# A change to a kernel

A Trainium2 kernel in raw Bass. Each change is traced through the code before it is run; then its result is given, and at the end why.

## The inputs

The reference program's inputs, by name, type and shape:

~~~text
L0_attn_x: float32 [4, 1024, 128]
L0_attn_Wqkv_w: float32 [384, 128]
L0_attn_Wqkv_b: float32 [384]
L0_attn_gn_w: float32 [128]
L0_attn_gn_b: float32 [128]
L0_attn_out_w: float32 [128, 128]
L0_attn_out_b: float32 [128]
L0_ffn_router_w: float32 [16, 128]
L0_ffn_bias: float32 [16]
L0_ffn_gate_w: float32 [16, 128, 128]
L0_ffn_up_w: float32 [16, 128, 128]
L0_ffn_down_w: float32 [16, 128, 128]
L0_ffn_sh_gate_w: float32 [128, 256]
L0_ffn_sh_up_w: float32 [128, 256]
L0_ffn_sh_down_w: float32 [256, 128]
~~~

## The kernel

This version passes the check below. Parts that the changes do not touch are left out, as marked.

~~~python
from contextlib import ExitStack
import concourse.bass as bass
from concourse import mybir
F32 = mybir.dt.float32
F32R = mybir.dt.float32r
U32 = mybir.dt.uint32
ALU = mybir.AluOpType
ACT = mybir.ActivationFunctionType
AX = mybir.AxisListType
P = 128
HEAD = 4
EPS = 1e-5
# ... lines 13 to 15 left out
SHARED = 2
BLOCK = 512
TILES = BLOCK // P
NEAR_ZERO = 2.0 ** -24
def macaron_kernel(nc, x, Wqkv_w, Wqkv_b, gn_w, gn_b, out_w, out_b, router_w, bias,
                   gate_w, up_w, down_w, sh_gate_w, sh_up_w, sh_down_w, out):
    BATCH, SEQ, D = x.shape
    E = router_w.shape[0]
    UNITS = SHARED + E
    PAIR = 2 * UNITS
    BT = SEQ // P
    NBLK = BATCH * SEQ // BLOCK
    STEPS = 2 * NBLK
# ... lines 29 to 39 stand in the diff
    ctx = ExitStack()
    with ctx:
        def sb(name, shape, dt=F32):
            return ctx.enter_context(nc.sbuf_tensor(name, shape, dt))
        def pb(name):
            return ctx.enter_context(nc.psum_tensor(name, [P, 512], F32))
        def sem(name):
            return ctx.enter_context(nc.semaphore(name))
        X = sb("X", [P, BATCH * BT, P])
        W_in = sb("W_in", [P, UNITS, 3, P])
        W_hi = sb("W_hi", [P, UNITS, 3, P], F32R)
        W_lo = sb("W_lo", [P, UNITS, 3, P], F32R)
# ... lines 52 to 68 stand in the diff
        sil = sb("sil", [P, TILES, E])
        rcl = sb("rcl", [P, TILES, E])
        score = sb("score", [P, TILES, E])
        sel = sb("sel", [P, TILES, E])
# ... lines 73 to 94 left out
        ident = sb("ident", [P, P])
        half = sb("half", [P, BT])
        before = sb("before", [P, TILES, GROUPS, GROUPS])
# ... lines 98 to 100 left out
        R_in = sb("R_in", [E, P])
        RT_hi = sb("RT_hi", [P, E], F32R)
        RT_lo = sb("RT_lo", [P, E], F32R)
        ebias = sb("ebias", [P, TILES, E])
        Wq = sb("Wq", [P, P + 1])
        Wk_in = sb("Wk_in", [P, P])
        Wv_in = sb("Wv_in", [P, P])
        Wo_in = sb("Wo_in", [P, P])
# ... lines 109 to 111 left out
        bk = sb("bk", [P, 1])
        bvb = sb("bvb", [P, P])
        bob = sb("bob", [P, P])
        gw = sb("gw", [P, 1])
# ... lines 116 to 124 stand in the diff
        s_row = sb("s_row", [P, P])
        nmu = sb("nmu", [P, 1])
        P1 = sb("P1", [P, P])
# ... lines 128 to 143 left out
        gms = sb("gms", [P, 1])
        gsh = sb("gsh", [P, 1])
# ... lines 146 to 150 left out
        gateP = [pb("gateP0"), pb("gateP1")]
        upP = [pb("upP0"), pb("upP1")]
        yP = pb("yP")
        prepP = pb("prepP")
        backP = pb("backP")
        attP = pb("attP")
# ... lines 157 to 168 stand in the diff
        xt_done, xt_hi_ready, xt_lo_ready = sem("xt_done"), sem("xt_hi_ready"), sem("xt_lo_ready")
        logits_done, silu_route, route_seq = sem("logits_done"), sem("silu_route"), sem("route_seq")
        norm_seq = sem("norm_seq")
        z_ready, row_added = sem("z_ready"), sem("row_added")
        ct_done, ct_ready, ct_stored = sem("ct_done"), sem("ct_ready"), sem("ct_stored")
        cb_in = [sem(f"cb_in{i}") for i in range(E // ESEM)]
        stored = sem("stored")
        att_seq = sem("att_seq")
# ... lines 177 to 189 stand in the diff
            sp.dma_start(W_in[:, 0:SHARED, 2, :],
                         sh_down_w.rearrange("(s f) d -> f s d", s=SHARED)).then_inc(w_in[0], 16)
            for g in range(E // ESEM):
                for i, w in enumerate((gate_w, up_w, down_w)):
                    sp.dma_start(W_in[:, SHARED + g * ESEM:SHARED + (g + 1) * ESEM, i, :],
                                 w[g * ESEM:(g + 1) * ESEM].rearrange("e k m -> k e m")
                                 ).then_inc(w_in[1 + g], 16)
                if g == 0:
                    sp.dma_start(X[:, TILES:BT, :], x_v[0][:, TILES:BT, :]).then_inc(x_rest, 16)
            for b in range(1, BATCH):
                sp.dma_start(X[:, b * BT:(b + 1) * BT, :], x_v[b]).then_inc(x_rest, 16)
            def spread_weights(t, first):
                sp.wait_ge(ct_ready, t + 1)
                sp.dma_start(combT[bass.ds(t, 1)].rearrange("o e n -> (o e) n"),
                             CT[:, :]).then_inc(ct_stored, 16)
# ... lines 205 to 211 stand in the diff
            def store(t):
                sp.wait_ge(x_updated, t + 1)
                blk = t - NBLK
                dst = out_v[bass.ds(blk // 2, 1), bass.ds(blk % 2, 1)]
                sp.dma_start(dst.rearrange("b h p j d -> (b h p) j d"),
                             X[:, bass.ds(blk * TILES, TILES), :]).then_inc(stored, 16)
            spread_weights(0, True)
            with sp.Fori(1, NBLK + 1) as t:
                spread_weights(t, False)
            with sp.Fori(NBLK + 1, STEPS) as t:
                spread_weights(t, False)
                store(t - 1)
            store(STEPS - 1)
# ... lines 225 to 249 stand in the diff
            pool.memset(Gc[:, :], 0.0).then_inc(const_seq, 1)
            pool.iota(enum[:, :, :, :], pattern=[[0, TILES], [1, E], [0, TOP_K]], base=0,
                      channel_multiplier=0, allow_small_or_imprecise_dtypes=True).then_inc(const_seq, 1)
            pool.wait_ge(const_seq, 9)
            pool.affine_select(out=before[:, :, :, :], in_=before[:, :, :, :], compare_op=ALU.is_ge,
                               fill=0.0, base=-1, pattern=[[0, TILES], [1, GROUPS], [-1, GROUPS]],
                               channel_multiplier=0).then_inc(const_seq, 1)
            heads = blk1[:, :].rearrange("p (h c) -> p h c", c=HEAD)
            pool.affine_select(out=heads, in_=heads, compare_op=ALU.is_ge, fill=0.0, base=0,
                               pattern=[[-HEAD, P // HEAD], [0, HEAD]],
                               channel_multiplier=1).then_inc(const_seq, 1)
            pool.wait_ge(const_seq, 11)
# ... lines 262 to 297 stand in the diff
            with pool.Fori(ATT0, ATT1) as p:
                pair(p, False, True, False)
            with pool.Fori(ATT1, LAST) as p:
                pair(p, False, False, False)
            pair(LAST, False, False, True)
        @block.tensor
        def _(pe):
            def product(dst, hi_w, lo_w, hi_x, lo_x, start, stop):
                pe.matmul(dst, hi_w, hi_x, start=start, stop=False)
                pe.matmul(dst, lo_w, hi_x, start=False, stop=False)
                return pe.matmul(dst, hi_w, lo_x, start=False, stop=stop)
            def down(n, u, t):
                w = u % UNITS
# ... lines 311 to 318 stand in the diff
                    mm = pe.transpose(backP[:, j * P:(j + 1) * P], YT[:, j * P:(j + 1) * P], ident[:, :])
                mm.then_inc(y_back, 1)
            def transpose_next(t):
                pe.wait_ge(xn_ready, t + 1)
                for j in range(TILES):
                    mm = pe.transpose(prepP[:, j * P:(j + 1) * P], XN[:, j, :], ident[:, :])
                mm.then_inc(xt_done, 1)
            def logits(t, q):
                pe.wait_ge(xt_lo_ready, t + 1)
                for j in range(TILES):
                    hi, lo = XT_hi[:, q, j * P:(j + 1) * P], XT_lo[:, q, j * P:(j + 1) * P]
                    mm = product(prepP[:, j * E:(j + 1) * E], hi, lo, RT_hi[:, :], RT_lo[:, :], True, True)
                mm.then_inc(logits_done, 1)
            def transpose_weights(t):
                pe.wait_ge(route_seq, ROUTE_OPS * (t + 1))
                for j in range(TILES):
                    mm = pe.transpose(prepP[0:E, j * P:(j + 1) * P], comb[:, j, :], ident[:, :])
                mm.then_inc(ct_done, 1)
            def attention_stage(u, b):
                v = ATT_OPS * b
# ... lines 339 to 345 stand in the diff
                        mm = pe.transpose(attP[:, j * P:(j + 1) * P], XA[:, g * TILES + j, 0:P], ident[:, :])
                    mm.then_inc(att_pe, 1)
                if u == 16:
                    pe.wait_ge(att_act, 6 * b + 2)
                    for j in range(BT):
                        mm = pe.matmul(attP[:, 0:P + 1], XA[:, j, 0:P], XA[:, j, :],
                                       start=(j == 0), stop=(j == BT - 1))
# ... lines 353 to 368 stand in the diff
                if u == 24:
# ... lines 370 to 391 stand in the diff
                        mm = pe.matmul(attP[:, j * P:(j + 1) * P], XAT[:, g * TILES + j, :], Bm[:, :],
                                       start=True, stop=True)
                    mm.then_inc(att_pe, 1)
            def pair(p, first, attention, last):
                n, t0 = PAIR * p, 2 * p
                for u in range(PAIR + (LAG if last else 0)):
                    w, s = u % UNITS, u // UNITS
                    if u < PAIR:
                        if first and u < UNITS:
# ... lines 401 to 415 stand in the diff
                        if w == 7:
                            logits(t0 + s + 1, (s + 1) % 2)
                        if w == 16:
# ... lines 419 to 433 stand in the diff
            with pe.Fori(ATT1, LAST) as p:
                pair(p, False, False, False)
            pair(LAST, False, False, True)
            transpose_back(STEPS - 1)
        @block.scalar
        def _(act):
            def split_high(unit):
                if unit == 0:
                    act.wait_ge(w_in[0], 48)
                if unit >= SHARED and (unit - SHARED) % ESEM == 0:
                    act.wait_ge(w_in[1 + (unit - SHARED) // ESEM], 48)
                act.copy(W_hi[:, unit, :, :], W_in[:, unit, :, :]).then_inc(w_hi_done, 1)
# ... lines 446 to 451 stand in the diff
            def route_silu(t):
                act.wait_ge(route_seq, ROUTE_OPS * t + 3)
                act.activation(sil[:, :, :], lg[:, :, :], ACT.Silu).then_inc(silu_route, 1)
            def copy_weights(t):
                act.wait_ge(ct_done, t + 1)
                if not (isinstance(t, int) and t == 0):
# ... lines 458 to 463 stand in the diff
                    act.copy(XAT[:, g * TILES:(g + 1) * TILES, :], attP[:, :]).then_inc(att_act, 1)
                if u == 17:
                    act.wait_ge(att_pe, 12 * b + 3)
                    act.copy(GS[:, :], attP[:, 0:P + 1]).then_inc(att_act, 1)
                if u == 23:
                    act.wait_ge(att_pe, 12 * b + 6)
                    act.copy(AT[:, :], attP[:, 0:P + 1]).then_inc(att_act, 1)
                    act.copy(Am[:, :], attP[:, 2 * P:3 * P]).then_inc(att_act, 1)
                if u == 30:
                    act.wait_ge(att_pe, 12 * b + 10)
                    act.copy(Bm[:, :], attP[:, 0:P]).then_inc(att_act, 1)
            def pair(p, first, attention, last):
                n, t0 = PAIR * p, 2 * p
                for u in range(PAIR + (LAG + 1 if last else 0)):
                    w, s = u % UNITS, u // UNITS
                    if w == LAG and not (first and s == 0):
                        copy_y(t0 + s - 1)
                    if u < PAIR:
                        act.wait_ge(gate_done, n + u + 1)
                        if not (first and u < 2):
                            act.wait_ge(mul_done, n + u - 1)
                        act.activation(S[:, u % 2, :], gateP[u % 2][:, :], ACT.Silu).then_inc(silu_done, 1)
                    if first and u + LAG < UNITS:
                        split_high(u + LAG)
                    if u <= PAIR and not (first and u == 0):
                        v = u - 1
# ... lines 490 to 500 stand in the diff
                            route_silu(t0 + s + 1)
                        if w == 17:
# ... lines 503 to 518 stand in the diff
            with act.Fori(ATT1, LAST) as p:
                pair(p, False, False, False)
# ... lines 521 to 533 stand in the diff
                dve.wait_ge(seq, base + 3)
                dve.tensor_tensor(var_out, tmp[:, 3, :], tmp[:, 4, :], ALU.add).then_inc(seq, 1)
            def stats(t, blk):
                for j in range(TILES):
# ... lines 538 to 551 stand in the diff
                                  ALU.subtract).then_inc(xt_lo_ready, 1)
            G16 = TILES * GROUPS
            def route(t, part):
                base = ROUTE_OPS * t
                sel4 = sel[:, :, :].rearrange("p t (g i) -> p (t g) i", i=PER_GROUP)
                if part == 0:
                    dve.wait_ge(logits_done, t + 1)
                    flat = prepP[:, 0:TILES * E]
# ... lines 560 to 618 left out
                if part == 5:
                    for j in range(TILES):
                        ins = dve.max(top8[:, j, :], masked[:, j, :])
                    ins.then_inc(route_seq, 1)
                if part == 6:
                    for j in range(TILES):
                        ins = dve.max_index(idx8[:, j, :], top8[:, j, :], masked[:, j, :])
# ... lines 626 to 646 left out
            def residual(t, blk):
                dve.wait_ge(y_back, t + 1)
                xb = X[:, bass.ds(blk * TILES, TILES), :].rearrange("p j d -> p (j d)")
                dve.scalar_tensor_tensor(xb, backP[:, :], 0.5, xb, ALU.mult,
                                         ALU.add).then_inc(x_updated, 1)
            def attention_stage(u, b):
                v = ATT_OPS * b
                if 6 < u <= 9 or u == 10:
# ... lines 655 to 657 left out
                    for j in (j0, j0 + 1):
                        ins = dve.bn_stats(ast[:, j, :], X[:, bass.ds(b * BT + j, 1), :]
# ... lines 660 to 675 stand in the diff
                                      ALU.mult).then_inc(att_seq, 1)
                    dve.tensor_scalar(Gc[:, P:P + 1], GS[:, P:P + 1], 1.0 / SEQ, None, ALU.mult)
                    dve.tensor_scalar(nmu[:, :], GS[:, P:P + 1], -1.0 / SEQ / SEQ, None, ALU.mult)
# ... lines 679 to 685 stand in the diff
                                             ALU.mult, ALU.add).then_inc(att_seq, 1)
                    dve.scalar_tensor_tensor(Gc[:, 0:P], attP[:, 2 * P:3 * P], nmu[:, :], Gn[:, :],
                                             ALU.mult, ALU.add).then_inc(att_seq, 1)
                if u == 21:
# ... lines 690 to 696 stand in the diff
                    dve.wait_ge(att_act, 6 * b + 5)
                    dve.tensor_tensor(quad[:, :], attP[:, 0:P], AT[:, 0:P], ALU.mult).then_inc(att_seq, 1)
# ... lines 699 to 711 stand in the diff
                    dve.wait_ge(att_pe, 12 * b + 9)
# ... lines 713 to 726 stand in the diff
                    dve.tensor_scalar(zb[:, :], ones[:, :], z1[:, :], None, ALU.mult).then_inc(att_seq, 1)
                if u == 30:
                    dve.wait_ge(att_pe, 12 * b + 10)
                    dve.wait_ge(att_act, 6 * b + 6)
                    dve.tensor_tensor(brow[:, :], attP[:, P:2 * P], bob[:, :], ALU.add).then_inc(att_seq, 1)
# ... lines 732 to 738 stand in the diff
                    g = (u - 32) // 2
                    xb = X[:, bass.ds(b * BT + g * TILES, TILES), :].rearrange("p j d -> p (j d)")
# ... lines 741 to 782 stand in the diff
                            route(t, w - 8)
                    if attention:
# ... lines 785 to 798 stand in the diff
                route(0, part)
            pair(0, True, False, False)
            with dve.Fori(ATT0, ATT1) as p:
                pair(p, False, True, False)
# ... lines 803 to 808 stand in the diff
        "L0_ffn_up_w", "L0_ffn_down_w", "L0_ffn_sh_gate_w", "L0_ffn_sh_up_w", "L0_ffn_sh_down_w"]
_OUTS = [((4, 1024, 128), "float32")]
# ... lines 811 to 828 left out
~~~

## The check

Each version is built for the chip and then run in the instruction-level simulator with its race detector on. The run must end, and the outputs must be finite and agree with the reference within bounds. A version can fail by a data race, a semaphore race, a deadlock, NaN or inf, wrong values, a read of memory that it has not written, or a refusal by the build. The simulator fills memory that was never written with NaN and refuses most reads of bytes that still belong to an earlier tile. The race detector takes semaphore waits and drains, with what follows from them, as order. Queue order serves between TensorE's matmuls and transposes, except in the row-tile case below; on another engine it does not order a compute instruction's write after an earlier compute instruction's read, whatever the distance. It also counts as data races, when nothing orders them, two engines on one PSUM bank and 32-partition quadrant, reads included; two matmuls from different row tiles of one tiling mode into one bank and quadrant; and two Pool instructions in which different Q7 cores both read or both write the same 16 partitions, the cores being counted from each operand's start partition. A wait on an engine's compute instruction covers its earlier compute instructions. Most reads of SBUF or PSUM bytes last written under another tensor's name are refused, padding included.

## Change 1, to the kernel above

~~~diff
--- before.py
+++ after.py
@@ -29,11 +29,15 @@
     PAIRS = STEPS // 2
     LAST = PAIRS - 1
     ATT0, ATT1 = 1, BATCH + 1
-    LAG = 3
+    LAG = 4
+    SUS = 3
+    SLOTS = 4
+    POOL_WEIGHTED = (9, 11, 13, 15)
     ESEM = 4
     ROUTE_OPS = 27
+    IDENT_AT = 4
     CONSTS = 12
-    ATT_OPS = 21
+    ATT_OPS = 20
     assert D == P and BT * P == SEQ and NBLK == 2 * BATCH and E == GROUPS * PER_GROUP
     x_v = x.rearrange("b (p j) d -> b p j d", j=BT)
     out_v = out.rearrange("b (p h j) d -> b h p j d", h=2, j=TILES)
@@ -52,17 +56,18 @@
         XT_hi = sb("XT_hi", [P, 2, BLOCK], F32R)
         XT_lo = sb("XT_lo", [P, 2, BLOCK], F32R)
         S = sb("S", [P, 2, BLOCK])
-        SU = sb("SU", [P, 2, BLOCK])
-        A = sb("A", [P, 3, BLOCK])
-        A_hi = sb("A_hi", [P, 3, BLOCK], F32R)
-        A_lo = sb("A_lo", [P, 3, BLOCK], F32R)
+        SU = sb("SU", [P, SUS, BLOCK])
+        A = sb("A", [P, SLOTS, BLOCK])
+        A_hi = sb("A_hi", [P, SLOTS, BLOCK], F32R)
+        A_lo = sb("A_lo", [P, SLOTS, BLOCK], F32R)
         CB = sb("CB", [P, E, BLOCK])
         YT = sb("YT", [P, BLOCK])
         bst = sb("bst", [P, TILES, 6])
         parts = sb("parts", [P, 5, TILES])
-        mean = sb("mean", [P, TILES])
+        nmean = sb("nmean", [P, TILES])
         vareps = sb("vareps", [P, TILES])
         rstd = sb("rstd", [P, TILES])
+        shift = sb("shift", [P, TILES])
         XN = sb("XN", [P, TILES, P])
         lg = sb("lg", [P, TILES, E])
         near = sb("near", [P, TILES, E])
@@ -116,9 +121,10 @@
         gb = sb("gb", [P, 1])
         ast = sb("ast", [P, BT, 6])
         aparts = sb("aparts", [P, 5, BT])
-        amean = sb("amean", [P, BT])
+        anmean = sb("anmean", [P, BT])
         avar = sb("avar", [P, BT])
         arstd = sb("arstd", [P, BT])
+        ashift = sb("ashift", [P, BT])
         XA = sb("XA", [P, BT, P + 1])
         XAT = sb("XAT", [P, BT, P])
         GS = sb("GS", [P, P + 1])
@@ -157,12 +163,13 @@
         combT = nc.dram_tensor("combT", [STEPS, E, BLOCK], F32, kind="Internal").ap()
         x_first, x_rest = sem("x_first"), sem("x_rest")
         w_in = [sem(f"w_in{i}") for i in range(1 + E // ESEM)]
-        small_in = sem("small_in")
+        router_in, small_in = sem("router_in"), sem("small_in")
         const_seq = sem("const_seq")
         w_hi_done, w_lo_done = sem("w_hi_done"), sem("w_lo_done")
         setup_psum, setup_sb = sem("setup_psum"), sem("setup_sb")
         gate_done, up_done, down_done = sem("gate_done"), sem("up_done"), sem("down_done")
-        silu_done, mul_done, weighted = sem("silu_done"), sem("mul_done"), sem("weighted")
+        silu_done, mul_done = sem("silu_done"), sem("mul_done")
+        weighted, pool_weighted = sem("weighted"), sem("pool_weighted")
         high_done, low_done = sem("high_done"), sem("low_done")
         y_copied, y_back, x_updated = sem("y_copied"), sem("y_back"), sem("x_updated")
         stats_seq, rstd_ready, xn_ready = sem("stats_seq"), sem("rstd_ready"), sem("xn_ready")
@@ -177,13 +184,21 @@
         att_pow = sem("att_pow")
         att_pe = sem("att_pe")
         att_act = sem("att_act")
+        xa_ready = sem("xa_ready")
         attended = sem("attended")
         block = ctx.enter_context(nc.Block())
-        def mod(p, m):
-            return p % m
+        VE = E - len(POOL_WEIGHTED)
+        POOLED = len(POOL_WEIGHTED)
+        def weighted_by(step, w):
+            if w in POOL_WEIGHTED:
+                return pool_weighted, POOLED * step + POOL_WEIGHTED.index(w) + 1
+            return weighted, VE * step + sum(v not in POOL_WEIGHTED for v in range(SHARED, w + 1))
         @block.sync
         def _(sp):
             sp.dma_start(X[:, 0:TILES, :], x_v[0][:, 0:TILES, :]).then_inc(x_first, 16)
+            sp.dma_start(R_in[:, :], router_w).then_inc(router_in, 16)
+            sp.dma_start(ebias[:, :, :], bias.unsqueeze(0).unsqueeze(0).broadcast_to([P, TILES, E])
+                         ).then_inc(router_in, 16)
             for i, w in enumerate((sh_gate_w, sh_up_w)):
                 sp.dma_start(W_in[:, 0:SHARED, i, :],
                              w.rearrange("d (s f) -> d s f", s=SHARED)).then_inc(w_in[0], 16)
@@ -205,7 +220,11 @@
                 sp.wait_ge(ct_stored, 16 * (t + 1))
                 for g in range(E // ESEM):
                     if not first:
-                        sp.wait_ge(weighted, E * (t - 1) + (g + 1) * ESEM)
+                        units = range(SHARED + g * ESEM, SHARED + (g + 1) * ESEM)
+                        for pooled in (False, True):
+                            mine = [w for w in units if (w in POOL_WEIGHTED) == pooled]
+                            if mine:
+                                sp.wait_ge(*weighted_by(t - 1, mine[-1]))
                     src = combT[bass.ds(t, 1), g * ESEM:(g + 1) * ESEM, :]
                     sp.dma_start(CB[:, g * ESEM:(g + 1) * ESEM, :],
                                  src.broadcast_to([P, ESEM, BLOCK])).then_inc(cb_in[g], 16)
@@ -225,25 +244,24 @@
             sp.wait_ge(stored, 16 * NBLK)
         @block.gpsimd
         def _(pool):
-            for dst, src in ((R_in[:, :], router_w),
-                             (Wq[:, 0:P], Wqkv_w[0:P]),
-                             (Wq[:, P:P + 1], Wqkv_b[0:P].unsqueeze(1)),
-                             (Wk_in[:, :], Wqkv_w[P:2 * P]),
-                             (Wv_in[:, :], Wqkv_w[2 * P:3 * P]),
-                             (Wo_in[:, :], out_w),
-                             (bk[:, :], Wqkv_b[P:2 * P].unsqueeze(1)),
-                             (gw[:, :], gn_w.unsqueeze(1)),
-                             (gb[:, :], gn_b.unsqueeze(1)),
-                             (bvb[:, :], Wqkv_b[2 * P:3 * P].unsqueeze(0).broadcast_to([P, P])),
-                             (bob[:, :], out_b.unsqueeze(0).broadcast_to([P, P])),
-                             (ebias[:, :, :], bias.unsqueeze(0).unsqueeze(0).broadcast_to([P, TILES, E]))):
-                pool.dma_start(dst, src).then_inc(small_in, 16)
+            def split_low(unit):
+                pool.wait_ge(w_hi_done, unit + 1)
+                pool.tensor_tensor(W_lo[:, unit, :, :], W_in[:, unit, :, :],
+                                   W_hi[:, unit, :, :].bitcast(F32),
+                                   ALU.subtract).then_inc(w_lo_done, 1)
+            def step_rstd(t):
+                pool.wait_ge(stats_seq, 4 * (t + 1))
+                pool.tensor_tensor(rstd[:, :], vareps[:, :], half[:, 0:TILES],
+                                   ALU.pow).then_inc(rstd_ready, 1)
+                pool.wait_ge(rstd_ready, 2 * t + 1)
+                pool.tensor_tensor(shift[:, :], nmean[:, :], rstd[:, :], ALU.mult).then_inc(rstd_ready, 1)
             pool.memset(ident[:, :], 0.0).then_inc(const_seq, 1)
             pool.memset(half[:, :], -0.5).then_inc(const_seq, 1)
             pool.memset(ones[:, :], 1.0).then_inc(const_seq, 1)
             pool.wait_ge(const_seq, 1)
             pool.affine_select(out=ident[:, :], in_=ident[:, :], compare_op=ALU.not_equal, fill=1.0,
                                base=0, pattern=[[-1, P]], channel_multiplier=1).then_inc(const_seq, 1)
+            step_rstd(0)
             pool.memset(before[:, :, :, :], 1.0).then_inc(const_seq, 1)
             pool.memset(XA[:, :, :], 1.0).then_inc(const_seq, 1)
             pool.memset(blk1[:, :], 1.0).then_inc(const_seq, 1)
@@ -262,36 +280,34 @@
             pool.affine_select(out=heads, in_=heads, compare_op=ALU.is_ge, fill=0.0, base=HEAD - 1,
                                pattern=[[HEAD, P // HEAD], [0, HEAD]],
                                channel_multiplier=-1).then_inc(const_seq, 1)
-            def split_low(unit):
-                pool.wait_ge(w_hi_done, unit + 1)
-                pool.tensor_tensor(W_lo[:, unit, :, :], W_in[:, unit, :, :],
-                                   W_hi[:, unit, :, :].bitcast(F32),
-                                   ALU.subtract).then_inc(w_lo_done, 1)
-            def step_rstd(t):
-                pool.wait_ge(stats_seq, 4 * (t + 1))
-                pool.tensor_tensor(rstd[:, :], vareps[:, :], half[:, 0:TILES],
-                                   ALU.pow).then_inc(rstd_ready, 1)
             def pair(p, first, attention, last):
                 n = PAIR * p
                 for u in range(PAIR):
                     w, s = u % UNITS, u // UNITS
                     if first and u + LAG < UNITS:
                         split_low(u + LAG)
+                    if w in POOL_WEIGHTED:
+                        pool.wait_ge(mul_done, n + u + 1)
+                        pool.wait_ge(cb_in[(w - SHARED) // ESEM], 16 * (2 * p + s + 1))
+                        pool.tensor_tensor(A[:, u % SLOTS, :], SU[:, u % SUS, :], CB[:, w - SHARED, :],
+                                           ALU.mult).then_inc(pool_weighted, 1)
                     if w == 1 and not (last and s == 1):
                         step_rstd(2 * p + s + 1)
                     if attention and u == 10:
                         pool.wait_ge(att_seq, ATT_OPS * (p - ATT0) + 4)
                         pool.tensor_tensor(arstd[:, :], avar[:, :], half[:, :],
                                            ALU.pow).then_inc(att_pow, 1)
+                        pool.wait_ge(att_pow, 3 * (p - ATT0) + 1)
+                        pool.tensor_tensor(ashift[:, :], anmean[:, :], arstd[:, :],
+                                           ALU.mult).then_inc(att_pow, 1)
                     if attention and u == 28:
-                        pool.wait_ge(att_seq, ATT_OPS * (p - ATT0) + 16)
+                        pool.wait_ge(att_seq, ATT_OPS * (p - ATT0) + 15)
                         pool.tensor_tensor(grstd[:, :], gvar[:, :], half[:, 0:1],
                                            ALU.pow).then_inc(att_pow, 1)
                     pool.wait_ge(high_done, n + u + 1)
-                    pool.tensor_tensor(A_lo[:, u % 3, :], A[:, u % 3, :],
-                                       A_hi[:, u % 3, :].bitcast(F32),
+                    pool.tensor_tensor(A_lo[:, u % SLOTS, :], A[:, u % SLOTS, :],
+                                       A_hi[:, u % SLOTS, :].bitcast(F32),
                                        ALU.subtract).then_inc(low_done, 1)
-            step_rstd(0)
             for unit in range(LAG):
                 split_low(unit)
             pair(0, True, False, False)
@@ -311,8 +327,8 @@
                 if w == 0 and not (isinstance(t, int) and t == 0):
                     pe.wait_ge(y_copied, t)
                 pe.wait_ge(low_done, n + u + 1)
-                product(yP[:, :], W_hi[:, w, 2, :], W_lo[:, w, 2, :], A_hi[:, u % 3, :],
-                        A_lo[:, u % 3, :], w == 0, w == UNITS - 1).then_inc(down_done, 1)
+                product(yP[:, :], W_hi[:, w, 2, :], W_lo[:, w, 2, :], A_hi[:, u % SLOTS, :],
+                        A_lo[:, u % SLOTS, :], w == 0, w == UNITS - 1).then_inc(down_done, 1)
             def transpose_back(t):
                 pe.wait_ge(y_copied, t + 1)
                 for j in range(TILES):
@@ -339,7 +355,7 @@
                 if u in (12, 14):
                     g = (u - 12) // 2
                     if g == 0:
-                        pe.wait_ge(att_seq, v + 5)
+                        pe.wait_ge(xa_ready, b + 1)
                     else:
                         pe.wait_ge(att_act, 6 * b + 1)
                     for j in range(TILES):
@@ -353,16 +369,16 @@
                     mm.then_inc(att_pe, 1)
                 if u == 18:
                     pe.wait_ge(att_act, 6 * b + 3)
-                    pe.wait_ge(att_seq, v + 6)
+                    pe.wait_ge(att_seq, v + 5)
                     pe.matmul(attP[:, 0:P], GS[:, 0:P], WvT[:, :], start=True, stop=True)
                     pe.matmul(attP[:, P:2 * P], s_row[:, :], WvT[:, :], start=True, stop=True)
                     pe.matmul(attP[:, 2 * P:3 * P], s_row[:, :], ident[:, :],
                               start=True, stop=True).then_inc(att_pe, 1)
                 if u == 20:
-                    pe.wait_ge(att_seq, v + 9)
+                    pe.wait_ge(att_seq, v + 8)
                     pe.matmul(attP[:, 0:P], WkT[:, :], P1[:, :], start=True, stop=True).then_inc(att_pe, 1)
                 if u == 22:
-                    pe.wait_ge(att_seq, v + 11)
+                    pe.wait_ge(att_seq, v + 10)
                     pe.matmul(attP[:, 0:P + 1], Mm[:, :], Wq[:, :], start=True, stop=True)
                     pe.matmul(attP[:, 2 * P:3 * P], Wq[:, 0:P], Mm[:, :],
                               start=True, stop=True).then_inc(att_pe, 1)
@@ -370,22 +386,22 @@
                     pe.wait_ge(att_act, 6 * b + 5)
                     pe.matmul(attP[:, 0:P + 1], Am[:, :], Gc[:, :], start=True, stop=True).then_inc(att_pe, 1)
                 if u == 26:
-                    pe.wait_ge(att_seq, v + 13)
+                    pe.wait_ge(att_seq, v + 12)
                     pe.matmul(attP[:, 2 * P:2 * P + 1], blkm[:, :], chmean[:, :],
                               start=True, stop=True).then_inc(att_pe, 1)
                 if u == 27:
-                    pe.wait_ge(att_seq, v + 15)
+                    pe.wait_ge(att_seq, v + 14)
                     pe.matmul(attP[:, 3 * P:3 * P + 1], blkm[:, :], dev2[:, :],
                               start=True, stop=True).then_inc(att_pe, 1)
                 if u == 29:
-                    pe.wait_ge(att_seq, v + 20)
+                    pe.wait_ge(att_seq, v + 19)
                     pe.matmul(attP[:, 0:P], ATs[:, :], WoT[:, :], start=True, stop=True)
                     pe.matmul(attP[:, P:2 * P], zb[:, :], WoT[:, :], start=True, stop=True).then_inc(att_pe, 1)
                 if u in (31, 33):
                     g = (u - 31) // 2
                     if g == 0:
                         pe.wait_ge(att_act, 6 * b + 6)
-                        pe.wait_ge(att_seq, v + 21)
+                        pe.wait_ge(att_seq, v + 20)
                     else:
                         pe.wait_ge(attended, 2 * b + 1)
                     for j in range(TILES):
@@ -401,15 +417,18 @@
                             pe.wait_ge(w_lo_done, u + 1)
                         if w == 0:
                             pe.wait_ge(xt_lo_ready, t0 + s + 1)
-                        if not (first and u < 2):
-                            pe.wait_ge(mul_done, n + u - 1)
-                        for i, (dst, done) in enumerate(((gateP[u % 2], gate_done), (upP[u % 2], up_done))):
+                        for i, (dst, done, left) in enumerate(((gateP[u % 2], gate_done, silu_done),
+                                                               (upP[u % 2], up_done, mul_done))):
+                            if not (first and u < 2):
+                                pe.wait_ge(left, n + u - 1)
                             product(dst[:, :], W_hi[:, w, i, :], W_lo[:, w, i, :], XT_hi[:, s, :],
                                     XT_lo[:, s, :], True, True).then_inc(done, 1)
                     if not (first and u < LAG):
                         down(n, u - LAG, t0 + (u - LAG) // UNITS)
                     if w == 5 and not (first and s == 0):
                         transpose_back(t0 + s - 1)
+                    if first and u == 3:
+                        transpose_weights(0)
                     if not (last and s >= 1):
                         if w == 4:
                             transpose_next(t0 + s + 1)
@@ -419,15 +438,16 @@
                             transpose_weights(t0 + s + 1)
                     if attention:
                         attention_stage(u, p - ATT0)
-            pe.wait_ge(const_seq, CONSTS)
+            pe.wait_ge(const_seq, IDENT_AT)
+            pe.wait_ge(router_in, 32)
+            pe.transpose(attP[:, 3 * P:3 * P + E], R_in[:, :], ident[0:E, 0:E]).then_inc(setup_psum, 1)
             transpose_next(0)
-            pe.wait_ge(small_in, 16 * 12)
+            pe.wait_ge(setup_sb, 2)
+            logits(0, 0)
+            pe.wait_ge(small_in, 16 * 10)
             for i, w in enumerate((Wk_in, Wv_in, Wo_in)):
-                pe.transpose(attP[:, i * P:(i + 1) * P], w[:, :], ident[:, :])
-            pe.transpose(attP[:, 3 * P:3 * P + E], R_in[:, :], ident[0:E, 0:E]).then_inc(setup_psum, 1)
-            pe.wait_ge(setup_sb, 5)
-            logits(0, 0)
-            transpose_weights(0)
+                mm = pe.transpose(attP[:, i * P:(i + 1) * P], w[:, :], ident[:, :])
+            mm.then_inc(setup_psum, 1)
             pair(0, True, False, False)
             with pe.Fori(ATT0, ATT1) as p:
                 pair(p, False, True, False)
@@ -446,6 +466,13 @@
             def copy_y(t):
                 act.wait_ge(down_done, UNITS * (t + 1))
                 act.copy(YT[:, :], yP[:, :]).then_inc(y_copied, 1)
+            def normalise(t, blk):
+                act.wait_ge(rstd_ready, 2 * (t + 1))
+                for j in range(TILES):
+                    ins = act.activation(XN[:, j, :], X[:, bass.ds(blk * TILES + j, 1), :]
+                                         .rearrange("p o d -> p (o d)"), ACT.Identity,
+                                         scale=rstd[:, j:j + 1], bias=shift[:, j:j + 1])
+                ins.then_inc(xn_ready, 1)
             def next_high(t, q):
                 act.wait_ge(xt_done, t + 1)
                 act.copy(XT_hi[:, q, :], prepP[:, :]).then_inc(xt_hi_ready, 1)
@@ -458,6 +485,15 @@
                     act.wait_ge(ct_stored, 16 * t)
                 act.copy(CT[:, :], prepP[0:E, :]).then_inc(ct_ready, 1)
             def attention_stage(u, b):
+                if u in (11, 12):
+                    if u == 11:
+                        act.wait_ge(att_pow, 3 * b + 2)
+                    for j in range(TILES * (u - 11), TILES * (u - 10)):
+                        ins = act.activation(XA[:, j, 0:P], X[:, bass.ds(b * BT + j, 1), :]
+                                             .rearrange("p o d -> p (o d)"), ACT.Identity,
+                                             scale=arstd[:, j:j + 1], bias=ashift[:, j:j + 1])
+                    if u == 12:
+                        ins.then_inc(xa_ready, 1)
                 if u in (13, 15):
                     g = (u - 13) // 2
                     act.wait_ge(att_pe, 12 * b + 1 + g)
@@ -490,11 +526,15 @@
                         if v % UNITS < SHARED:
                             act.wait_ge(mul_done, n + v + 1)
                         else:
-                            act.wait_ge(weighted, E * t0 + v // UNITS * E + v % UNITS - SHARED + 1)
-                        if not (first and v < 3):
-                            act.wait_ge(down_done, n + v - 2)
-                        act.copy(A_hi[:, v % 3, :], A[:, v % 3, :]).then_inc(high_done, 1)
+                            act.wait_ge(*weighted_by(t0 + v // UNITS, v % UNITS))
+                        if not (first and v < SLOTS):
+                            act.wait_ge(down_done, n + v + 1 - SLOTS)
+                        act.copy(A_hi[:, v % SLOTS, :], A[:, v % SLOTS, :]).then_inc(high_done, 1)
+                    if first and u == 4:
+                        copy_weights(0)
                     if not (last and s >= 1):
+                        if w == 2:
+                            normalise(t0 + s + 1, 2 * ((p + s) % BATCH) + (1 - s))
                         if w == 5:
                             next_high(t0 + s + 1, (s + 1) % 2)
                         if w == 9:
@@ -503,16 +543,30 @@
                             copy_weights(t0 + s + 1)
                     if attention:
                         attention_stage(u, p - ATT0)
+            for dst, src in ((Wq[:, 0:P], Wqkv_w[0:P]),
+                             (Wq[:, P:P + 1], Wqkv_b[0:P].unsqueeze(1)),
+                             (Wk_in[:, :], Wqkv_w[P:2 * P]),
+                             (Wv_in[:, :], Wqkv_w[2 * P:3 * P]),
+                             (Wo_in[:, :], out_w),
+                             (bk[:, :], Wqkv_b[P:2 * P].unsqueeze(1)),
+                             (gw[:, :], gn_w.unsqueeze(1)),
+                             (gb[:, :], gn_b.unsqueeze(1)),
+                             (bvb[:, :], Wqkv_b[2 * P:3 * P].unsqueeze(0).broadcast_to([P, P])),
+                             (bob[:, :], out_b.unsqueeze(0).broadcast_to([P, P]))):
+                act.dma_start(dst, src).then_inc(small_in, 16)
+            normalise(0, 0)
             next_high(0, 0)
             act.wait_ge(setup_psum, 1)
+            act.copy(RT_hi[:, :], attP[:, 3 * P:3 * P + E]).then_inc(setup_sb, 1)
+            for unit in range(SHARED):
+                split_high(unit)
+            act.wait_ge(setup_psum, 2)
             act.copy(WkT[:, :], attP[:, 0:P]).then_inc(setup_sb, 1)
             act.copy(WvT[:, :], attP[:, P:2 * P]).then_inc(setup_sb, 1)
             act.copy(WoT[:, :], attP[:, 2 * P:3 * P]).then_inc(setup_sb, 1)
-            act.copy(RT_hi[:, :], attP[:, 3 * P:3 * P + E]).then_inc(setup_sb, 1)
-            for unit in range(LAG):
+            route_silu(0)
+            for unit in range(SHARED, LAG):
                 split_high(unit)
-            route_silu(0)
-            copy_weights(0)
             pair(0, True, False, False)
             with act.Fori(ATT0, ATT1) as p:
                 pair(p, False, True, False)
@@ -521,13 +575,13 @@
             pair(LAST, False, False, True)
         @block.vector
         def _(dve):
-            def merge_stats(seq, base, halves, mean_out, var_out, tmp):
+            def merge_stats(seq, base, halves, nmean_out, var_out, tmp):
                 dve.wait_ge(seq, base + 1)
                 dve.tensor_tensor(tmp[:, 0, :], halves[:, :, 1], halves[:, :, 4], ALU.add)
                 dve.tensor_tensor(tmp[:, 1, :], halves[:, :, 1], halves[:, :, 4], ALU.subtract)
                 dve.tensor_tensor(tmp[:, 2, :], halves[:, :, 2], halves[:, :, 5], ALU.add).then_inc(seq, 1)
                 dve.wait_ge(seq, base + 2)
-                dve.tensor_scalar(mean_out, tmp[:, 0, :], 0.5, None, ALU.mult)
+                dve.tensor_scalar(nmean_out, tmp[:, 0, :], -0.5, None, ALU.mult)
                 dve.scalar_tensor_tensor(tmp[:, 3, :], tmp[:, 1, :], 0.25, tmp[:, 1, :], ALU.mult, ALU.mult)
                 dve.tensor_scalar(tmp[:, 4, :], tmp[:, 2, :], 1.0 / P, EPS, ALU.mult,
                                   ALU.add).then_inc(seq, 1)
@@ -538,14 +592,7 @@
                     ins = dve.bn_stats(bst[:, j, :], X[:, bass.ds(blk * TILES + j, 1), :]
                                        .rearrange("p o d -> p (o d)"))
                 ins.then_inc(stats_seq, 1)
-                merge_stats(stats_seq, 4 * t, bst, mean[:, :], vareps[:, :], parts)
-            def normalise(t, blk):
-                dve.wait_ge(rstd_ready, t + 1)
-                for j in range(TILES):
-                    ins = dve.tensor_scalar(XN[:, j, :], X[:, bass.ds(blk * TILES + j, 1), :]
-                                            .rearrange("p o d -> p (o d)"),
-                                            mean[:, j:j + 1], rstd[:, j:j + 1], ALU.subtract, ALU.mult)
-                ins.then_inc(xn_ready, 1)
+                merge_stats(stats_seq, 4 * t, bst, nmean[:, :], vareps[:, :], parts)
             def next_low(t, q):
                 dve.wait_ge(xt_hi_ready, t + 1)
                 dve.tensor_tensor(XT_lo[:, q, :], prepP[:, :], XT_hi[:, q, :].bitcast(F32),
@@ -660,16 +707,7 @@
                                            .rearrange("p o d -> p (o d)"))
                     if u == 10:
                         ins.then_inc(att_seq, 1)
-                        merge_stats(att_seq, v, ast, amean[:, :], avar[:, :], aparts)
-                if u in (11, 12):
-                    if u == 11:
-                        dve.wait_ge(att_pow, 2 * b + 1)
-                    for j in range(TILES * (u - 11), TILES * (u - 10)):
-                        ins = dve.tensor_scalar(XA[:, j, 0:P], X[:, bass.ds(b * BT + j, 1), :]
-                                                .rearrange("p o d -> p (o d)"),
-                                                amean[:, j:j + 1], arstd[:, j:j + 1], ALU.subtract, ALU.mult)
-                    if u == 12:
-                        ins.then_inc(att_seq, 1)
+                        merge_stats(att_seq, v, ast, anmean[:, :], avar[:, :], aparts)
                 if u == 17:
                     dve.wait_ge(att_act, 6 * b + 3)
                     dve.tensor_scalar(s_row[:, :], ones[:, :], GS[:, P:P + 1], None,
@@ -679,7 +717,7 @@
                     dve.tensor_scalar(Gn[:, :], GS[:, 0:P], 1.0 / SEQ, None, ALU.mult).then_inc(att_seq, 1)
                 if u == 19:
                     dve.wait_ge(att_pe, 12 * b + 4)
-                    dve.wait_ge(att_seq, v + 7)
+                    dve.wait_ge(att_seq, v + 6)
                     dve.scalar_tensor_tensor(P1[:, :], bvb[:, :], GS[:, P:P + 1], attP[:, 0:P],
                                              ALU.mult, ALU.add)
                     dve.scalar_tensor_tensor(rv[:, :], bvb[:, :], float(SEQ), attP[:, P:2 * P],
@@ -690,7 +728,7 @@
                     dve.wait_ge(att_pe, 12 * b + 5)
                     dve.scalar_tensor_tensor(Mf[:, :], rv[:, :], bk[:, :], attP[:, 0:P],
                                              ALU.mult, ALU.add).then_inc(att_seq, 1)
-                    dve.wait_ge(att_seq, v + 10)
+                    dve.wait_ge(att_seq, v + 9)
                     dve.tensor_tensor(Mm[:, :], Mf[:, :], blk1[:, :], ALU.mult).then_inc(att_seq, 1)
                 if u == 25:
                     dve.wait_ge(att_pe, 12 * b + 7)
@@ -699,13 +737,13 @@
                     dve.tensor_tensor(chmean[:, :], attP[:, P:P + 1], AT[:, P:P + 1],
                                       ALU.add).then_inc(att_seq, 1)
                 if u == 26:
-                    dve.wait_ge(att_seq, v + 13)
+                    dve.wait_ge(att_seq, v + 12)
                     dve.tensor_reduce(chvar[:, :], quad[:, :], AX.X, ALU.add)
                     dve.wait_ge(att_pe, 12 * b + 8)
                     dve.tensor_copy(gmean[:, :], attP[:, 2 * P:2 * P + 1])
                     dve.tensor_tensor(dev[:, :], chmean[:, :], attP[:, 2 * P:2 * P + 1],
                                       ALU.subtract).then_inc(att_seq, 1)
-                    dve.wait_ge(att_seq, v + 14)
+                    dve.wait_ge(att_seq, v + 13)
                     dve.scalar_tensor_tensor(dev2[:, :], dev[:, :], dev[:, :], chvar[:, :],
                                              ALU.mult, ALU.add).then_inc(att_seq, 1)
                 if u == 27:
@@ -713,14 +751,14 @@
                     dve.tensor_scalar(gvar[:, :], attP[:, 3 * P:3 * P + 1], EPS, None,
                                       ALU.add).then_inc(att_seq, 1)
                 if u == 28:
-                    dve.wait_ge(att_pow, 2 * b + 2)
+                    dve.wait_ge(att_pow, 3 * b + 3)
                     dve.tensor_tensor(gsc1[:, :], grstd[:, :], gw[:, :], ALU.mult).then_inc(att_seq, 1)
-                    dve.wait_ge(att_seq, v + 17)
+                    dve.wait_ge(att_seq, v + 16)
                     dve.tensor_tensor(gms[:, :], gmean[:, :], gsc1[:, :], ALU.mult)
                     dve.tensor_scalar(ATs[:, :], AT[:, 0:P], gsc1[:, :], None, ALU.mult).then_inc(att_seq, 1)
+                    dve.wait_ge(att_seq, v + 17)
+                    dve.tensor_tensor(gsh[:, :], gb[:, :], gms[:, :], ALU.subtract).then_inc(att_seq, 1)
                     dve.wait_ge(att_seq, v + 18)
-                    dve.tensor_tensor(gsh[:, :], gb[:, :], gms[:, :], ALU.subtract).then_inc(att_seq, 1)
-                    dve.wait_ge(att_seq, v + 19)
                     dve.scalar_tensor_tensor(z1[:, :], AT[:, P:P + 1], gsc1[:, :], gsh[:, :],
                                              ALU.mult, ALU.add).then_inc(z_ready, 1)
                     dve.wait_ge(z_ready, b + 1)
@@ -732,7 +770,7 @@
                 if u in (31, 33):
                     g = (u - 31) // 2
                     xb = X[:, bass.ds(b * BT + g * TILES, TILES), :]
-                    dve.wait_ge(att_seq, v + 21)
+                    dve.wait_ge(att_seq, v + 20)
                     dve.tensor_tensor(xb, xb, brow[:, :].unsqueeze(1).broadcast_to([P, TILES, P]),
                                       ALU.add).then_inc(row_added, 1)
                 if u in (32, 34):
@@ -741,42 +779,47 @@
                     dve.wait_ge(att_pe, 12 * b + 11 + g)
                     dve.wait_ge(row_added, 2 * b + 1 + g)
                     dve.tensor_tensor(xb, attP[:, :], xb, ALU.add).then_inc(attended, 1)
+            def weight(p, u, first):
+                n, w, s = PAIR * p, u % UNITS, u // UNITS
+                if w < SHARED or w in POOL_WEIGHTED:
+                    return
+                e = w - SHARED
+                dve.wait_ge(mul_done, n + u + 1)
+                if e % ESEM == 0 or w - 1 in POOL_WEIGHTED:
+                    dve.wait_ge(cb_in[e // ESEM], 16 * (2 * p + s + 1))
+                if not (first and u < SLOTS):
+                    dve.wait_ge(low_done, n + u + 1 - SLOTS)
+                dve.tensor_tensor(A[:, u % SLOTS, :], SU[:, u % SUS, :], CB[:, e, :],
+                                  ALU.mult).then_inc(weighted, 1)
             def pair(p, first, attention, last):
                 n, t0 = PAIR * p, 2 * p
                 for u in range(PAIR):
                     w, s = u % UNITS, u // UNITS
                     if w in (13, 14) and not (last and s == 1):
                         dve.wait_ge(route_seq, ROUTE_OPS * (t0 + s + 1) + (21 if w == 13 else 22))
+                    if not (first and u == 0):
+                        weight(p, u - 1, first)
                     dve.wait_ge(silu_done, n + u + 1)
                     dve.wait_ge(up_done, n + u + 1)
                     if w < SHARED:
-                        if not (first and u < 3):
-                            dve.wait_ge(low_done, n + u - 2)
-                        dve.tensor_tensor(A[:, u % 3, :], upP[u % 2][:, :], S[:, u % 2, :],
-                                          ALU.mult).then_inc(mul_done, 1)
+                        if not (first and u < SLOTS):
+                            dve.wait_ge(low_done, n + u + 1 - SLOTS)
+                        dst = A[:, u % SLOTS, :]
                     else:
-                        e = w - SHARED
-                        dve.tensor_tensor(SU[:, u % 2, :], upP[u % 2][:, :], S[:, u % 2, :],
-                                          ALU.mult).then_inc(mul_done, 1)
-                        dve.wait_ge(mul_done, n + u + 1)
-                        if e % ESEM == 0:
-                            dve.wait_ge(cb_in[e // ESEM], 16 * (t0 + s + 1))
-                        if not (first and u < 3):
-                            dve.wait_ge(low_done, n + u - 2)
-                        dve.tensor_tensor(A[:, u % 3, :], SU[:, u % 2, :], CB[:, e, :],
-                                          ALU.mult).then_inc(weighted, 1)
+                        if (w - SUS) in POOL_WEIGHTED:
+                            dve.wait_ge(*weighted_by(t0 + s, w - SUS))
+                        dst = SU[:, u % SUS, :]
+                    dve.tensor_tensor(dst, upP[u % 2][:, :], S[:, u % 2, :], ALU.mult).then_inc(mul_done, 1)
                     if w == 6 and not (first and s == 0):
-                        residual(t0 + s - 1, 2 * mod(p - 1 + s, BATCH) + (1 - s))
+                        residual(t0 + s - 1, 2 * ((p - 1 + s) % BATCH) + (1 - s))
                     if not (last and s == 1):
-                        t, blk = t0 + s + 1, 2 * mod(p + s, BATCH) + (1 - s)
+                        t, blk = t0 + s + 1, 2 * ((p + s) % BATCH) + (1 - s)
                         if w == 0:
                             if first and s == 0:
                                 dve.wait_ge(x_rest, 16 * BATCH)
                             if not first:
                                 dve.wait_ge(mul_done, n)
                             stats(t, blk)
-                        if w == 2:
-                            normalise(t, blk)
                         if w == 5:
                             next_low(t, (s + 1) % 2)
                         if 8 <= w < 16:
@@ -785,14 +828,13 @@
                         attention_stage(u, p - ATT0)
             dve.wait_ge(x_first, 16)
             stats(0, 0)
-            normalise(0, 0)
+            dve.wait_ge(setup_sb, 1)
+            dve.tensor_tensor(RT_lo[:, :], attP[:, 3 * P:3 * P + E], RT_hi[:, :].bitcast(F32),
+                              ALU.subtract).then_inc(setup_sb, 1)
             next_low(0, 0)
+            dve.wait_ge(router_in, 32)
             dve.wait_ge(const_seq, CONSTS)
             dve.tensor_scalar(blkm[:, :], blk1[:, :], 1.0 / HEAD, None, ALU.mult)
-            dve.wait_ge(setup_sb, 4)
-            dve.tensor_tensor(RT_lo[:, :], attP[:, 3 * P:3 * P + E], RT_hi[:, :].bitcast(F32),
-                              ALU.subtract).then_inc(setup_sb, 1)
-            dve.wait_ge(small_in, 16 * 12)
             for part in range(8):
                 if part in (5, 6):
                     dve.wait_ge(route_seq, 21 if part == 5 else 22)
@@ -803,6 +845,7 @@
             with dve.Fori(ATT1, LAST) as p:
                 pair(p, False, False, False)
             pair(LAST, False, False, True)
+            weight(LAST, PAIR - 1, False)
             residual(STEPS - 1, NBLK - 1)
 _INS = ["L0_attn_x", "L0_attn_Wqkv_w", "L0_attn_Wqkv_b", "L0_attn_gn_w", "L0_attn_gn_b",
         "L0_attn_out_w", "L0_attn_out_b", "L0_ffn_router_w", "L0_ffn_bias", "L0_ffn_gate_w",
~~~

### Trace

1. Hunks in order.
- Constants: LAG 3→4, new SUS=3, SLOTS=4, POOL_WEIGHTED, IDENT_AT, ATT_OPS 21→20.
- Buffers: SU gets 3 slots; A, A_hi and A_lo get 4; mean→nmean, amean→anmean; shift and ashift are new.
- Semaphores: router_in, pool_weighted and xa_ready are new; weighted_by is a helper.
- sync: R_in and ebias loads move here; CB reload waits are split by engine.
- Pool: its loads go; step_rstd moves earlier and computes shift; four products per step are added; A_lo uses u % SLOTS.
- PE: attention counts shift by one; gate and up wait separately; transpose_weights(0) moves to u == 3; setup is reordered.
- Act: gains normalise, the XA normalisation and the small loads; copy_weights(0) moves to u == 4.
- DVE: loses normalise; weight(u-1) runs inside trip u, before its product.

2. Sizes. The code uses `w == 17`, attention trips up to 34 and `E // ESEM` groups. UNITS=18, E=16 and PAIR=36 fit these, so VE=12 and POOLED=4. weighted_by(0, 2) gives (weighted, 1); weighted_by(0, 9) gives (pool_weighted, 1); weighted_by(0, 17) gives (weighted, 12). Each count equals the number of increments up to that unit.

3. SBUF growth: SU +2 KiB, A, A_hi and A_lo +2 KiB each, plus small tiles. That is about 8 KiB per partition; the total cannot be formed from the printed lines.

4. Setup on attP. PE waits `const_seq` 4 (ident) and `router_in` 32, transposes R_in and raises setup_psum to 1. Act copies RT_hi (setup_sb 1), and DVE subtracts for RT_lo (setup_sb 2). PE waits for 2 before later writing Wk, Wv and Wo into that bank, so both readers have finished. Act's three copies wait setup_psum 2. The bank is handed over in turn.

5. Setup on prepP. transpose_next(0) waits xn_ready 1. Act's next_high and DVE's next_low read; logits(0, 0) waits xt_lo_ready 1, which follows both. route_silu(0) waits route_seq 3, and DVE's route parts then finish with route_seq 27. Nothing here needs a weight product, so the startup reaches pair(0) on every engine.

6. Pool's `half`. step_rstd(0) now precedes the waits on const_seq 9 and 11, and reads half, the second memset, after waiting only const_seq 1. Is that read ordered? The memset of ones and the ident affine_select lie between on the same queue, and each core reads the partitions it wrote itself. The Trainium skill warns that consecutive Pool instructions are no barrier between different cores, which is not this case. No semaphore covers this read; it stays a possible weakness rather than a proven one.

7. Act's attention counts. att_pow now rises three times per batch: 3b+1 for arstd, 3b+2 for ashift, 3b+3 for grstd. Act waits 3b+2 and DVE waits 3b+3. att_seq loses one increment at u=12, and every later wait drops by one, 20 per batch. These agree.

8. First pair, where the weights are made. Who supplies cb_in[0] for step 0? Only spread_weights(0, True) on sync, which opens with `sp.wait_ge(ct_ready, t + 1)`, hence ct_ready ≥ 1. ct_ready is raised only by `act.copy(CT[:, :], prepP[0:E, :]).then_inc(ct_ready, 1)` in copy_weights. The call before pair(0) is removed; the first call is now `if first and u == 4: copy_weights(0)`.

9. Act's trips in pair(0).
- u=0: gate 0, silu 0, split_high(4), no high part.
- u=1: silu 1, then v=0, a shared unit, waiting mul_done 1.
- u=2: silu 2, v=1, waiting mul_done 2; then normalise(1, ...).
- u=3: waits gate_done 4 and mul_done 2, silu 3, split_high(7). Then v=2, and 2 % 18 is not below SHARED, so `act.wait_ge(*weighted_by(t0 + v // UNITS, v % UNITS))` waits weighted ≥ 1.
The copy at u=4 stands behind this wait on Act's queue.

10. What raises weighted to 1? DVE trip u=3 calls weight(0, 2, True): w=2, e=0, not in POOL_WEIGHTED. It waits mul_done 3, which trip 2 has given. Since e % ESEM is 0, it then waits `cb_in[0]` ≥ 16 before the product that raises weighted. Pool cannot raise it either; its first product is at w=9 and uses another semaphore.

11. The circle: Act at u=3 waits for weighted 1; DVE's weight(0, 2) waits for cb_in[0] 16; sync waits for ct_ready 1; ct_ready needs Act's copy at u=4, behind the first wait. Can PE open it? Its transpose_weights(0) at u=3 needs only route_seq 27 and raises ct_done, but that merely readies Act's copy. Are there earlier increments of cb_in or ct_ready? cb_in rises only in spread_weights and ct_ready only in copy_weights. All lines of Act's trip up to the wait are printed, so the circle closes on every schedule.

12. Remaining places. PE's transpose_next(1) at u=4 waits only xn_ready 2, given at Act trip 2, so it could overwrite prepP before copy_weights(0) reads it. PE trip 4 needs silu_done 3, mul_done 3 and then down(0) with low_done 1. Act's high(0) and Pool's low(0) supply the last, so PE can get there. The copy on the other side is never issued, so that conflict does not materialise.

13. Pool's product at w=9 writes A[u % 4], which Pool's own low(u-4) read. The waits reaching it show low_done only through unit u-5: DVE's weight(u-1) waits n+u-4, and PE's down(u-4) follows up(u). For w=11, 13 and 15 the previous pool_weighted, waited by Act, covers it. The w=9 write looks unordered, but it needs mul_done 10, beyond the stop at unit 2.

14. Weighing. The races of steps 12 and 13 lie past the block, and the read of half in step 6 is early but doubtful. The circle of step 11 depends on no timing: Act, DVE and sync wait on one another in the first pair. The forecast is a run that stops in pair(0) with these engines waiting.

Verdict before the run: it deadlocks (chance of passing: 3 in 100).

### Result

The version failed with a data race.

~~~text
RaceCondition: Single-core race (core 0)
READ(half) without proper synchronization with prior op WRITE(half) which is Pool instruction #6, but this READ is only synchronized with Pool instructions through #5.
Prior Instruction I-233 :  PL Memset out=[dt.float32@half_set:[[8, 128], [1, 8]]] mode=Const constant=3204448256  update:S[const_seq]++1
Current Instruction I-240 :  PL TensorTensor wait:S[stats_seq]>=4 out=[dt.float32@rstd_set:[[4, 128], [1, 4]]] in=[dt.float32@vareps_set:[[4, 128], [1, 4]], dt.float32@half_set:[[8, 128], [1, 4]]] op=AluOpType.pow  update:S[rstd_ready]++1
~~~

## Trying a fix

Step 6 found it: READ(half) is step_rstd(0)'s pow, I-240; WRITE(half) is I-233, Pool instruction #6, whose increment makes const_seq 2, while the wait for 1 reaches only #5. Step 13's unit-9 product relies on Pool queue order likewise and needs low_done n + u - 3.

~~~diff
--- before.py
+++ after.py
@@ -259,5 +259,5 @@
             pool.memset(half[:, :], -0.5).then_inc(const_seq, 1)
             pool.memset(ones[:, :], 1.0).then_inc(const_seq, 1)
-            pool.wait_ge(const_seq, 1)
+            pool.wait_ge(const_seq, 2)
             pool.affine_select(out=ident[:, :], in_=ident[:, :], compare_op=ALU.not_equal, fill=1.0,
                                base=0, pattern=[[-1, P]], channel_multiplier=1).then_inc(const_seq, 1)
@@ -290,4 +290,5 @@
                         pool.wait_ge(mul_done, n + u + 1)
                         pool.wait_ge(cb_in[(w - SHARED) // ESEM], 16 * (2 * p + s + 1))
+                        pool.wait_ge(low_done, n + u + 1 - SLOTS)
                         pool.tensor_tensor(A[:, u % SLOTS, :], SU[:, u % SUS, :], CB[:, w - SHARED, :],
                                            ALU.mult).then_inc(pool_weighted, 1)
~~~

Count 2 covers the memsets of ident and half, so I-240 is ordered. The added low_done wait asks for a Pool result issued four units before, so it cannot block. Neither line opens the circle of steps 8 to 11: Act's trip 3 waits for weighted 1 while ct_ready 1 stands behind it. That second fault, hidden by the race, should now stop the run in pair(0). Chance of passing: 3 in 100.

The patched version deadlocked.

~~~text
DeadlockException: Deadlock detected!
simulate(): machine quiescent with 31 timeline(s) still parked — deadlock:
  core 0 I-1051: parked on DeviceAcquire { device: Engine { engine: PE, component: WAIT_STAGE }, role: OTHER, parts: DeviceParts { mask: 65535, mode: 0 } }
  core 0 I-1051: parked on SemWait { wait: SyncWait { sync_type: semaphore, id: 118, ant_name: Some("mul_done"), wait_mode: sem_ge_imm, wait_value: Some(4), wait_reg: None }, receive_overhead_ns: 29 }
  core 0 I-1052: parked on DeviceAcquire { device: Engine { engine: PE, component: WAIT_STAGE }, role: OTHER, parts: DeviceParts { mask: 65535, mode: 0 } }
  core 0 I-1053: parked on DeviceAcquire { device: Engine { engine: PE, component: WAIT_STAGE }, role: OTHER, parts: DeviceParts { mask: 65535, mode: 0 } }
[cut]
~~~

### A second try, on top of the first

The first patch held: the race on half is gone, and the deadlock it hid now shows. The message is cut, but PE is parked on mul_done 4, its wait before up of unit 5. So DVE has made products 0 to 2 and stands in trip 3, where weight(0, 2) waits for cb_in[0] 16. Sync fills CB only after ct_ready 1. Act raises that in copy_weights(0) at u == 4, behind its trip-3 wait for weighted 1, which weight(0, 2) would give. This is the circle of steps 8 to 11, set off by the move to u == 4. The copy must precede Act's trip-3 high part. At u == 2 it also stands before normalise(1), so xn_ready 2 covers its read of prepP before transpose_next(1) overwrites that bank, which mends step 12.

~~~diff
--- before.py
+++ after.py
@@ -532,5 +532,5 @@
                             act.wait_ge(down_done, n + v + 1 - SLOTS)
                         act.copy(A_hi[:, v % SLOTS, :], A[:, v % SLOTS, :]).then_inc(high_done, 1)
-                    if first and u == 4:
+                    if first and u == 2:
                         copy_weights(0)
                     if not (last and s >= 1):
~~~

Act's trip 2 now waits for ct_done 1 from PE's trip 3. That trip needs silu_done 2, mul_done 2 and w_lo_done 4, all given without Act's trip 3, and route_seq 27 from DVE's setup. Sync can then fill CB before unit 2 is weighted. The prepP order holds too. The remaining risk is a later race or a wrong value in the attention or pooled parts, or in left-out lines; the recounted waits there agree. Chance of passing: 82 in 100.

The patched version passed the check.

The run confirms that both faults are gone in the simulator; the patched version was not run on a chip. The wait for const_seq 2, the smallest count that covers `half`, cures the race; moving `copy_weights(0)` ahead of Act's wait for weighted 1 cures the deadlock. No run tested the `low_done` wait alone. Act's trip 2 now stands until PE's trip 3 has transposed the weights, and the `normalise` call for step 1 waits behind it.

## Why change 1 failed

The check decides it: semaphore waits and drains count as order, and on an engine other than TensorE queue order does not serve between two compute instructions. Before the change `step_rstd(0)` stood behind `pool.wait_ge(const_seq, 9)` and `pool.wait_ge(const_seq, 11)`.

The second fault follows another rule: a wait on a queue holds back every later instruction there, so none of them may be what the wait depends on. Before the change `copy_weights(0)` ran ahead of `pair(0)`.

Whether a chip would be harmed by the early read is unclear. Both operands start at partition 0, so each core reads partitions it wrote itself, and the stale read the Trainium skill (GPSIMD Engine Reference) reports is across cores.

The trace in hindsight. Step 6 found the pair and even wrote "No semaphore covers this read", then called it "a possible weakness rather than a proven one". It assumed that one core's own queue order would serve. Step 14 repeated the error with "early but doubtful" and ranked the circle first, although the read comes before Pool's first `pair`.

The circle of steps 8 to 11 was real: the first try's run deadlocked once the race was gone, and moving `copy_weights(0)` to `u == 2` let the patched version pass. The overwrite of step 12 and the w=9 write of step 13 recount correctly, but no run reported either; the patched version orders both.

To carry over. When a call on an engine other than TensorE is moved up past semaphore waits, recount which increment follows the write of each operand it reads, and see that a wait or a drain before the call, or what follows from one, still covers that write; under this check a same-queue read that none of them covers is a race. When a call is moved down instead, see that no wait it now stands behind depends on it.
